# Batched self-attention with residual, then group normalisation over channel partners

A Trainium2 kernel in raw Bass, and a series of changes to it. Each change is traced through the code, then its result is given.

For each of B images the kernel projects `x`, scores 128-row tiles on TensorE into `s_ps`, takes row maxima on VectorE and exponentials on ScalarE, and accumulates the attended values in `o_ps`. The scaled residual goes back into `xy`, and a Gram matrix per image, normalised by channel norms, is summed into a channel-by-channel cosine table. From that table VectorE picks three partners per channel, and a last matmul leaves each channel's group mean and mean square in `o_ps`. GpSimd raises the variance to the power -0.5, and VectorE and ScalarE scale and shift `xy` image by image, after which SP and ScalarE issue the stores. Every engine runs its own program in one block, and counting semaphores such as `attended`, `inv_ready`, `shift_ready` and `v_out` order them.

## The inputs

The reference program's inputs, by name, type and shape:

~~~text
x: float32 [8, 128, 32, 32]
L0_conv_Wf: float32 [16, 128]
L0_conv_bf: float32 [16]
L0_conv_Wg: float32 [16, 128]
L0_conv_bg: float32 [16]
L0_conv_Wh: float32 [128, 128]
L0_conv_bh: float32 [128]
L0_conv_gamma: float32 [1]
L1_conv_gamma: float32 [128]
L1_conv_beta: float32 [128]
~~~

## The kernel

This version passes the check below.

~~~python
from contextlib import ExitStack
import numpy as np
import concourse.bass as bass
from concourse import mybir
F32 = mybir.dt.float32
F32R = mybir.dt.float32r
BF16 = mybir.dt.bfloat16
U32 = mybir.dt.uint32
ALU = mybir.AluOpType
ACT = mybir.ActivationFunctionType
AX_X = mybir.AxisListType.X
P = 128
BANK = 512
AHEAD = 4
PROBS = 6
PARTS = 5
PARTNERS = 3
NORM_FLOOR = 1e-12
GN_EPS = 1e-5
WARM_UPS = 8
WFG, BFG, NMASK, GAMMA, GNG, GNB, WHT = 0, 128, 129, 130, 131, 132, 133
BH, IDENT, IOTA, WIDE = WHT + 128, WHT + 256, WHT + 384, WHT + 512
WHOLE_FIRST = (0, 1, 2, 3, 4, 5, 6, 7)
WHOLE_LATER = (1, 4)
WHOLE_LAST = (1, 3, 5, 6)
SCORED_FIRST = (3, 5, 6, 7, 9, 10, 11, 12)
def build(nc, x, wide, out):
    B, C, N = x.shape
    T = N // P
    H = N // BANK
    KP = 4 * 16
    TH = T // H
    L = B - 1
    TILES = T * B
    assert C == P and H == 2 and T == 8 and B >= 3
    def is_split(n):
        return n % T not in (WHOLE_FIRST if n < T else WHOLE_LATER if n < T * L else WHOLE_LAST)
    SPLIT_TILES = [n for n in range(TILES) if is_split(n)]
    split_at = {n: i for i, n in enumerate(SPLIT_TILES)}
    def scored_by(n):
        return SCORED_FIRST[max(n, 0)] if n < T else min(n + AHEAD + 1, TILES)
    def handled(n, lag):
        if n < T:
            return range(scored_by(n - 1), scored_by(n))
        return range(scored_by(max(n - 1 - lag, T - 1)), scored_by(max(n - lag, T - 1)))
    def due(n, first, later):
        def through(k):
            return min(k + (first if k < T else later) + 1, TILES)
        return range(through(n - 1), through(n))
    with ExitStack() as ctx:
        def sb(name, shape, dt=F32):
            return ctx.enter_context(nc.sbuf_tensor(name, shape, dt))
        def ps(name, shape):
            return ctx.enter_context(nc.psum_tensor(name, shape, F32))
        def sem(name):
            return ctx.enter_context(nc.semaphore(name))
        xy = sb("xy", [P, B, N])
        wd = sb("wd", [P, WIDE])
        warm = sb("warm", [P, BANK], BF16)
        low_bias = sb("low_bias", [P, 1])
        fg_neg = sb("fg_neg", [P, N], F32R)
        fg_parts = [sb(f"fg_parts{i}", [P, N], F32R) for i in range(2)]
        g_rows = [sb(f"g_rows{i}", [P, N], F32R) for i in range(2)]
        values = [sb(f"values{i}", [P, T, P]) for i in range(2)]
        probs = [sb(f"probs{i}", [P, N]) for i in range(PROBS)]
        vnorm = [sb(f"vnorm{i}", [P, P]) for i in range(T)]
        probs_high = [sb(f"probs_high{i}", [P, N], F32R) for i in range(PARTS)]
        probs_low = [sb(f"probs_low{i}", [P, N], F32R) for i in range(PARTS)]
        v_high = [sb(f"v_high{i}", [P, P], F32R) for i in range(T)]
        v_low = [sb(f"v_low{i}", [P, P], F32R) for i in range(T)]
        nmax = sb("nmax", [P, T])
        rsum = sb("rsum", [P, T])
        rinv = sb("rinv", [P, T])
        v_sums = sb("v_sums", [P, T])
        squares = sb("squares", [P, N])
        yT = sb("yT", [P, T, 2 * P], F32R)
        gram_high = sb("gram_high", [P, P])
        gram_rows = sb("gram_rows", [P, P])
        sums = sb("sums", [P, H, B])
        last_sq = sb("last_sq", [P, H])
        stats = sb("stats", [P, 2 * B])
        nsq = sb("nsq", [P, B])
        rnorm = sb("rnorm", [P, B])
        mhalf = sb("mhalf", [P, B])
        cos = sb("cos", [P, P])
        half_cos = sb("half_cos", [P, P])
        others = sb("others", [P, P])
        y_turned = sb("y_turned", [P, T, P])
        nabs = sb("nabs", [P, P])
        top = sb("top", [P, 8])
        top_at = sb("top_at", [P, 8], U32)
        partner = sb("partner", [P, PARTNERS, P], BF16)
        ident_b = sb("ident_b", [P, P], BF16)
        memberT = sb("memberT", [P, P])
        shares = sb("shares", [P, 2 * B])
        mean = sb("mean", [P, B])
        msq = sb("msq", [P, B])
        var = sb("var", [P, B])
        inv = sb("inv", [P, B])
        scl = sb("scl", [P, B])
        msc = sb("msc", [P, B])
        minv = sb("minv", [P, B])
        shf = sb("shf", [P, B])
        s_ps = [ps(f"s_ps{i}", [P, N]) for i in range(2)]
        o_ps = ps("o_ps", [P, N])
        w_ps = ps("w_ps", [P, N])
        head_in = [sem("head_in0"), sem("head_in1")]
        x_in = [None] + [sem(f"x_in{b}") for b in range(1, B)]
        table_in = sem("table_in")
        wfg_in = sem("wfg_in")
        const_in = sem("const_in")
        warm_set = sem("warm_set")
        halves_set = sem("halves_set")
        zeros_set = sem("zeros_set")
        bias_ready = sem("bias_ready")
        fg_proj = sem("fg_proj")
        neg_ready = sem("neg_ready")
        parts_ready = sem("parts_ready")
        g_head = sem("g_head")
        g_moved = [sem("g_moved0"), sem("g_moved1")]
        v_proj = sem("v_proj")
        v_ready = sem("v_ready")
        scores = sem("scores")
        max_ready = sem("max_ready")
        exp_done = sem("exp_done")
        rinv_ready = sem("rinv_ready")
        high_ready = sem("high_ready")
        low_ready = sem("low_ready")
        vh_ready = sem("vh_ready")
        vl_ready = sem("vl_ready")
        vn_ready = sem("vn_ready")
        first_half = sem("first_half")
        attended = sem("attended")
        y_ready = sem("y_ready")
        sq_ready = sem("sq_ready")
        sq_last = sem("sq_last")
        sums_ready = sem("sums_ready")
        nsq_ready = sem("nsq_ready")
        rnorm_ready = sem("rnorm_ready")
        yT_made = sem("yT_made")
        yT_high = sem("yT_high")
        yT_ready = sem("yT_ready")
        gram_made = sem("gram_made")
        gram_half = sem("gram_half")
        gram_scaled = sem("gram_scaled")
        gram_turned = sem("gram_turned")
        gram_added = sem("gram_added")
        half_turned = sem("half_turned")
        others_added = sem("others_added")
        turned_in = [sem("turned_in0"), sem("turned_in1")]
        tail = sem("tail")
        ident_ready = sem("ident_ready")
        partners_ready = sem("partners_ready")
        member_T = sem("member_T")
        memberT_ready = sem("memberT_ready")
        mom_made = sem("mom_made")
        var_ready = sem("var_ready")
        inv_ready = sem("inv_ready")
        scale_ready = sem("scale_ready")
        shift_ready = sem("shift_ready")
        v_out = sem("v_out")
        a_head = sem("a_head")
        a_out = sem("a_out")
        stored = sem("stored")
        ident = wd[:, IDENT:IDENT + P]
        halves = [slice(h * BANK, (h + 1) * BANK) for h in range(H)]
        f_rows, g_part_rows = slice(0, KP), slice(KP, P)
        ACT_IMAGES = [b for b in range(B) if b % 3 == 2]
        VEC_IMAGES = [b for b in range(1, B) if b % 3 != 2]
        GROUPS = [slice(0, 1), slice(1, 3), slice(3, B)]
        def shifts_for(b):
            return next(n for n, g in enumerate(GROUPS) if b < g.stop) + 1
        block = ctx.enter_context(nc.Block())
        @block.sync
        def _(sp):
            for h in range(H):
                sp.dma_start(xy[:, 0, halves[h]], x[0][:, halves[h]]).then_inc(head_in[h], 16)
            for b in range(1, B):
                if b == 2:
                    sp.wait_ge(const_in, 16)
                sp.dma_start(xy[:, b, :], x[b]).then_inc(x_in[b], 16)
            for b in range(1, B):
                for h in range(H):
                    sp.wait_ge(parts_ready, H * b + h + 1)
                    sp.dma_start(g_rows[b % 2][f_rows, halves[h]].bitcast(F32),
                                 fg_parts[b % 2][g_part_rows, halves[h]].bitcast(F32)).then_inc(g_moved[h], 16)
            sp.wait_ge(v_out, 1)
            sp.dma_start(out[0][:, halves[0]], xy[:, 0, halves[0]]).then_inc(stored, 16)
            sp.wait_ge(a_head, 1)
            sp.dma_start(out[0][:, halves[1]], xy[:, 0, halves[1]]).then_inc(stored, 16)
            for n, b in enumerate(VEC_IMAGES):
                sp.wait_ge(v_out, n + 2)
                sp.dma_start(out[b], xy[:, b, :]).then_inc(stored, 16)
            sp.wait_ge(stored, 16 * (B + 1))
        @block.gpsimd
        def _(pool):
            nc.gpsimd.memset(mhalf[:, :], -0.5).then_inc(halves_set, 1)
            pool.wait_ge(halves_set, 1)
            for i in range(2):
                nc.gpsimd.memset(g_rows[i][g_part_rows, :].bitcast(F32), 0.0).then_inc(zeros_set, 1)
            pool.wait_ge(zeros_set, 2)
            def low_part(n):
                i = split_at[n]
                pool.wait_ge(high_ready, i + 1)
                nc.gpsimd.tensor_tensor(probs_low[i % PARTS][:, :], probs[n % PROBS][:, :],
                                        probs_high[i % PARTS][:, :].bitcast(F32),
                                        ALU.subtract).then_inc(low_ready, 1)
            def invert_norm(b):
                if b < L:
                    pool.wait_ge(sq_ready, b + 1)
                    nc.gpsimd.tensor_scalar(nsq[:, b:b + 1], stats[:, b + B:b + B + 1], NORM_FLOOR ** 2, None,
                                            ALU.max).then_inc(nsq_ready, 1)
                else:
                    pool.wait_ge(sq_ready, B)
                    pool.wait_ge(sq_last, 1)
                    nc.gpsimd.tensor_scalar(nsq[:, L:B], last_sq[:, 0:1], last_sq[:, 1:2], NORM_FLOOR ** 2,
                                            ALU.add, ALU.max).then_inc(nsq_ready, 1)
                pool.wait_ge(nsq_ready, b + 1)
                nc.gpsimd.tensor_tensor(rnorm[:, b:b + 1], nsq[:, b:b + 1], mhalf[:, 0:1],
                                        ALU.pow).then_inc(rnorm_ready, 1)
            def low_values(n):
                t = n % T
                pool.wait_ge(vn_ready, n + 1)
                pool.wait_ge(vh_ready, split_at[n] + 1)
                nc.gpsimd.tensor_tensor(v_low[t][:, :], vnorm[t][:, :], v_high[t][:, :].bitcast(F32),
                                        ALU.subtract).then_inc(vl_ready, 1)
            for b in range(B):
                for t in range(T):
                    slot = T * b + t
                    for n in handled(slot, 3):
                        if is_split(n):
                            low_part(n)
                    for n in due(slot, 2, 1):
                        if is_split(n):
                            low_values(n)
                    if b > 0 and t == 3:
                        invert_norm(b - 1)
            invert_norm(L)
            pool.wait_ge(table_in, 1)
            pool.wait_ge(var_ready, 1)
            for g in GROUPS:
                nc.gpsimd.tensor_tensor(inv[:, g], var[:, g], mhalf[:, g], ALU.pow).then_inc(inv_ready, 1)
        @block.scalar
        def _(act):
            act.dma_start(wd[:, 0:WHT], wide[:, 0:WHT]).then_inc(wfg_in, 16)
            act.dma_start(wd[:, WHT:WIDE], wide[:, WHT:WIDE]).then_inc(const_in, 16)
            act.wait_ge(halves_set, 1)
            nc.scalar.activation(inv[:, 0:1], mhalf[:, 0:1], ACT.Exp).then_inc(table_in, 1)
            def negate_high(b, h):
                act.wait_ge(fg_proj, H * b + h + 1)
                if b > 0:
                    act.wait_ge(parts_ready, H * (b - 1) + h + 1)
                nc.scalar.activation(fg_neg[:, halves[h]], w_ps[:, halves[h]], ACT.Identity,
                                     bias=low_bias[:, 0:1], scale=wd[:, NMASK:NMASK + 1]).then_inc(neg_ready, 1)
            def exp(n):
                act.wait_ge(max_ready, n + 1)
                if n >= PROBS:
                    act.wait_ge(attended, n - PROBS + 1)
                nc.scalar.activation(probs[n % PROBS][:, :], s_ps[n % 2][:, :], ACT.Exp,
                                     bias=nmax[:, n % T:n % T + 1],
                                     accum_out=rsum[:, n % T:n % T + 1]).then_inc(exp_done, 1)
            def high_part(n):
                i = split_at[n]
                act.wait_ge(exp_done, n + 1)
                if i >= PARTS:
                    act.wait_ge(attended, SPLIT_TILES[i - PARTS] + 1)
                nc.scalar.activation(probs_high[i % PARTS][:, :], probs[n % PROBS][:, :],
                                     ACT.Copy).then_inc(high_ready, 1)
            def high_values(n):
                b, t = divmod(n, T)
                act.wait_ge(rinv_ready, n + 1)
                act.wait_ge(v_ready, H * b + t // TH + 1)
                if b > 0:
                    act.wait_ge(attended, n - T + 1)
                nc.scalar.activation(v_high[t][:, :], values[b % 2][:, t, :], ACT.Copy,
                                     scale=rinv[:, t:t + 1]).then_inc(vh_ready, 1)
            act.wait_ge(wfg_in, 16)
            act.wait_ge(bias_ready, 1)
            for h in range(H):
                negate_high(0, h)
            for n in range(SCORED_FIRST[0]):
                exp(n)
            for b in range(B):
                for t in range(T):
                    slot = T * b + t
                    for n in handled(slot, 1):
                        exp(n)
                        if b == 0 and is_split(n):
                            high_part(n)
                    if b > 0:
                        for n in handled(slot, 2):
                            if is_split(n):
                                high_part(n)
                    for n in due(slot, 2, 2):
                        if is_split(n):
                            high_values(n)
                    if b == 0 and t == 0:
                        negate_high(1, 0)
                    if b == 0 and t == 1:
                        negate_high(1, 1)
                    if t == 7 and b + 2 < B:
                        negate_high(b + 2, 0)
                    if t == 0 and 0 < b < L:
                        negate_high(b + 1, 1)
                    if t == 2 and b > 0:
                        act.wait_ge(y_ready, H * b)
                        nc.scalar.activation(squares[:, :], xy[:, b - 1, :], ACT.Square,
                                             accum_out=stats[:, b - 1 + B:b + B]).then_inc(sq_ready, 1)
                    if t == 4 and b > 0:
                        act.wait_ge(yT_made, b)
                        nc.scalar.activation(yT[:, :, 0:P], w_ps[:, :].rearrange("p (t c) -> p t c", c=P),
                                             ACT.Copy).then_inc(yT_high, 1)
            act.wait_ge(y_ready, H * L + 1)
            nc.scalar.activation(squares[:, halves[0]], xy[:, L, halves[0]], ACT.Square,
                                 accum_out=last_sq[:, 0:1]).then_inc(sq_ready, 1)
            act.wait_ge(yT_made, L + 1)
            nc.scalar.activation(y_turned[:, 0:TH, :], s_ps[0][:, halves[0]].rearrange("p (t c) -> p t c", c=P),
                                 ACT.Copy).then_inc(turned_in[0], 1)
            act.wait_ge(shift_ready, 1)
            nc.scalar.activation(xy[:, 0, halves[1]], xy[:, 0, halves[1]], ACT.Identity, bias=shf[:, 0:1],
                                 scale=scl[:, 0:1]).then_inc(a_head, 1)
            for n, b in enumerate(ACT_IMAGES):
                act.wait_ge(shift_ready, shifts_for(b))
                nc.scalar.activation(xy[:, b, :], xy[:, b, :], ACT.Identity, bias=shf[:, b:b + 1],
                                     scale=scl[:, b:b + 1]).then_inc(a_out, 1)
                act.wait_ge(a_out, n + 1)
                act.dma_start(out[b], xy[:, b, :]).then_inc(stored, 16)
        @block.vector
        def _(dve):
            def row_max(n):
                dve.wait_ge(scores, n + 1)
                nc.vector.reduce_max(nmax[:, n % T:n % T + 1], s_ps[n % 2][:, :], AX_X,
                                     negate=True).then_inc(max_ready, 1)
            def invert_sum(n):
                dve.wait_ge(exp_done, n + 1)
                nc.vector.reciprocal(rinv[:, n % T:n % T + 1], rsum[:, n % T:n % T + 1]).then_inc(rinv_ready, 1)
            def scale_values(n):
                b, t = divmod(n, T)
                dve.wait_ge(rinv_ready, n + 1)
                dve.wait_ge(v_ready, H * b + t // TH + 1)
                if b > 0:
                    dve.wait_ge(attended, n - T + 1)
                nc.vector.tensor_scalar(vnorm[t][:, :], values[b % 2][:, t, :], rinv[:, t:t + 1], 0.0,
                                        ALU.mult, ALU.add, accum_out=v_sums[:, t:t + 1]).then_inc(vn_ready, 1)
            def parts(to, rows, h, done):
                nc.vector.scalar_tensor_tensor(to, w_ps[rows, halves[h]], wd[rows, BFG:BFG + 1],
                                               fg_neg[rows, halves[h]].bitcast(F32), ALU.add,
                                               ALU.add).then_inc(done, 1)
            def make_parts(b, h):
                dve.wait_ge(neg_ready, H * b + h + 1)
                parts(fg_parts[b % 2][:, halves[h]], slice(0, P), h, parts_ready)
            def add_value_bias(b, h, source):
                dve.wait_ge(v_proj, H * b + h + 1)
                bias = wd[:, BH:BH + P].rearrange("p (a c) -> p a c", a=1).to_broadcast([P, TH, P])
                nc.vector.tensor_tensor(values[b % 2][:, h * TH:(h + 1) * TH, :],
                                        source[:, halves[h]].rearrange("p (t c) -> p t c", c=P),
                                        bias, ALU.add).then_inc(v_ready, 1)
            def residual(b, h):
                nc.vector.scalar_tensor_tensor(xy[:, b, halves[h]], o_ps[:, halves[h]], wd[:, GAMMA:GAMMA + 1],
                                               xy[:, b, halves[h]], ALU.mult, ALU.add,
                                               accum_out=sums[:, h, b:b + 1]).then_inc(y_ready, 1)
            def low_part(tiles, source):
                nc.vector.tensor_tensor(yT[:, tiles, P:2 * P], source.rearrange("p (t c) -> p t c", c=P),
                                        yT[:, tiles, 0:P].bitcast(F32), ALU.subtract).then_inc(yT_ready, 1)
            def scale_gram(b, product):
                dve.wait_ge(gram_made, b + 1)
                dve.wait_ge(rnorm_ready, b + 1)
                nc.vector.tensor_scalar(gram_high[:, :], product[:, 0:P], rnorm[:, b:b + 1], 0.5,
                                        ALU.mult, ALU.mult).then_inc(gram_half, 1)
                dve.wait_ge(gram_half, b + 1)
                nc.vector.scalar_tensor_tensor(gram_rows[:, :], product[:, P:2 * P], rnorm[:, b:b + 1],
                                               gram_high[:, :], ALU.mult, ALU.add).then_inc(gram_scaled, 1)
            def add_gram(b, turned):
                dve.wait_ge(gram_turned, b + 1)
                dve.wait_ge(gram_added, b + 1)
                nc.vector.scalar_tensor_tensor(half_cos[:, :], turned, rnorm[:, b:b + 1], half_cos[:, :],
                                               ALU.mult, ALU.add).then_inc(gram_added, 1)
            nc.vector.memset(warm[:, :], 0.0).then_inc(warm_set, 1)
            nc.vector.memset(half_cos[:, :], 0.0).then_inc(gram_added, 1)
            dve.wait_ge(wfg_in, 16)
            nc.vector.tensor_tensor(low_bias[:, :], wd[:, BFG:BFG + 1], wd[:, NMASK:NMASK + 1],
                                    ALU.mult).then_inc(bias_ready, 1)
            for h in range(H):
                dve.wait_ge(neg_ready, h + 1)
                parts(g_rows[0][f_rows, halves[h]], g_part_rows, h, g_head)
                if h == 0:
                    make_parts(0, 0)
            dve.wait_ge(const_in, 16)
            add_value_bias(0, 0, o_ps)
            row_max(0)
            add_value_bias(0, 1, o_ps)
            row_max(1)
            invert_sum(0)
            make_parts(0, 1)
            row_max(2)
            scale_values(0)
            invert_sum(1)
            scale_values(1)
            nc.vector.tensor_copy(ident_b[:, :], ident).then_inc(ident_ready, 1)
            for b in range(B):
                for t in range(T):
                    slot = T * b + t
                    if t == 0 and b > 0:
                        dve.wait_ge(attended, T * b)
                        for h in range(H):
                            residual(b - 1, h)
                    if t == 1 and b < L:
                        make_parts(b + 1, 0)
                    if t == 2 and b == 0:
                        make_parts(1, 1)
                    if t in (2, 3) and 0 < b < L:
                        add_value_bias(b + 1, t - 2, w_ps)
                    if t in (3, 4) and b == 0:
                        add_value_bias(1, t - 3, w_ps)
                    if t == 5 and b > 0:
                        dve.wait_ge(yT_high, b)
                        for h in range(H):
                            low_part(slice(h * TH, (h + 1) * TH), w_ps[:, halves[h]])
                    if t == 6 and b > 0:
                        scale_gram(b - 1, w_ps)
                    if t == 7 and b > 0:
                        add_gram(b - 1, w_ps[:, BANK:BANK + P])
                    for n in handled(slot, 0):
                        row_max(n)
                    if t == 1 and 0 < b < L:
                        make_parts(b + 1, 1)
                    for n in due(slot, 2, 3):
                        invert_sum(n)
                    for n in due(slot, 2, 2):
                        scale_values(n)
            for h in range(H):
                if h == 0:
                    dve.wait_ge(first_half, 1)
                else:
                    dve.wait_ge(attended, TILES)
                residual(L, h)
            dve.wait_ge(y_ready, H * B)
            nc.vector.scalar_tensor_tensor(squares[:, halves[1]], xy[:, L, halves[1]], 1.0, xy[:, L, halves[1]],
                                           ALU.mult, ALU.mult, accum_out=last_sq[:, 1:2]).then_inc(sq_last, 1)
            dve.wait_ge(yT_made, L + 2)
            nc.vector.tensor_copy(y_turned[:, TH:T, :],
                                  s_ps[1][:, halves[0]].rearrange("p (t c) -> p t c", c=P)).then_inc(turned_in[1], 1)
            dve.wait_ge(gram_added, B)
            dve.wait_ge(half_turned, 1)
            nc.vector.tensor_tensor(others[:, :], w_ps[:, 0:P], half_cos[:, :], ALU.add).then_inc(others_added, 1)
            dve.wait_ge(sq_ready, B)
            dve.wait_ge(sq_last, 1)
            nc.vector.tensor_tensor(stats[:, 2 * B - 1:2 * B], last_sq[:, 0:1], last_sq[:, 1:2],
                                    ALU.add).then_inc(sums_ready, 1)
            dve.wait_ge(y_ready, H * B)
            nc.vector.tensor_tensor(stats[:, 0:B], sums[:, 0, :], sums[:, 1, :], ALU.add).then_inc(sums_ready, 1)
            dve.wait_ge(gram_made, B)
            dve.wait_ge(rnorm_ready, B)
            nc.vector.tensor_scalar(gram_rows[:, :], o_ps[:, 0:P], rnorm[:, L:B], None,
                                    ALU.mult).then_inc(gram_scaled, 1)
            steps = [0]
            def step(instruction):
                steps[0] += 1
                instruction.then_inc(tail, 1)
                dve.wait_ge(tail, steps[0])
            dve.wait_ge(gram_turned, B)
            dve.wait_ge(others_added, 1)
            step(nc.vector.scalar_tensor_tensor(cos[:, :], o_ps[:, BANK:BANK + P], rnorm[:, L:B], others[:, :],
                                                ALU.mult, ALU.add))
            step(nc.vector.scalar_tensor_tensor(nabs[:, :], cos[:, :], -1.0, cos[:, :], ALU.mult, ALU.min))
            step(nc.vector.max(top[:, :], nabs[:, :]))
            step(nc.vector.max_index(top_at[:, :], top[:, :], nabs[:, :]))
            iota = wd[:, IOTA:IOTA + P].rearrange("p (a c) -> p a c", a=1).to_broadcast([P, PARTNERS, P])
            at = top_at[:, 1:PARTNERS + 1].rearrange("p (k a) -> p k a", a=1).to_broadcast([P, PARTNERS, P])
            nc.vector.tensor_tensor(partner[:, :, :], iota, at, ALU.is_equal).then_inc(partners_ready, 1)
            dve.wait_ge(sums_ready, 2)
            nc.vector.tensor_scalar(shares[:, :], stats[:, :], 1.0 / ((PARTNERS + 1) * N), None,
                                    ALU.mult).then_inc(sums_ready, 1)
            dve.wait_ge(member_T, 1)
            nc.vector.tensor_copy(memberT[:, :], w_ps[:, 0:P]).then_inc(memberT_ready, 1)
            dve.wait_ge(mom_made, 1)
            step(nc.vector.tensor_copy(mean[:, :], o_ps[:, 0:B]))
            step(nc.vector.tensor_tensor(msq[:, :], mean[:, :], mean[:, :], ALU.mult))
            nc.vector.scalar_tensor_tensor(var[:, :], o_ps[:, B:2 * B], GN_EPS, msq[:, :], ALU.add,
                                           ALU.subtract).then_inc(var_ready, 1)
            step(nc.vector.tensor_scalar(msc[:, :], mean[:, :], wd[:, GNG:GNG + 1], -1.0, ALU.mult, ALU.mult))
            for n, g in enumerate(GROUPS):
                dve.wait_ge(inv_ready, n + 1)
                nc.vector.tensor_scalar(scl[:, g], inv[:, g], wd[:, GNG:GNG + 1], None,
                                        ALU.mult).then_inc(scale_ready, 1)
                if n == 0:
                    nc.vector.tensor_scalar(shf[:, g], msc[:, g], inv[:, g], wd[:, GNB:GNB + 1], ALU.mult,
                                            ALU.add).then_inc(shift_ready, 1)
                else:
                    step(nc.vector.tensor_tensor(minv[:, g], inv[:, g], msc[:, g], ALU.mult))
                    nc.vector.tensor_scalar(shf[:, g], minv[:, g], wd[:, GNB:GNB + 1], None,
                                            ALU.add).then_inc(shift_ready, 1)
                dve.wait_ge(scale_ready, n + 1)
                dve.wait_ge(shift_ready, n + 1)
                if n == 0:
                    nc.vector.tensor_scalar(xy[:, 0, halves[0]], xy[:, 0, halves[0]], scl[:, 0:1], shf[:, 0:1],
                                            ALU.mult, ALU.add).then_inc(v_out, 1)
                for b in VEC_IMAGES:
                    if shifts_for(b) == n + 1:
                        nc.vector.tensor_scalar(xy[:, b, :], xy[:, b, :], scl[:, b:b + 1], shf[:, b:b + 1],
                                                ALU.mult, ALU.add).then_inc(v_out, 1)
        @block.tensor
        def _(pe):
            def keep_warm(to):
                for _ in range(WARM_UPS):
                    nc.tensor.matmul(to[:, halves[0]], warm[:, 0:P], warm[:, :], start=True, stop=True)
            def project_fg(b, h):
                nc.tensor.matmul(w_ps[:, halves[h]], wd[:, WFG:WFG + P], xy[:, b, halves[h]],
                                 start=True, stop=True).then_inc(fg_proj, 1)
            def project_values(b, to, h):
                for t in range(h * TH, (h + 1) * TH):
                    last = nc.tensor.matmul(to[:, t * P:(t + 1) * P], xy[:, b, t * P:(t + 1) * P],
                                            wd[:, WHT:WHT + P], start=True, stop=True)
                last.then_inc(v_proj, 1)
            def score(n):
                b, t = divmod(n, T)
                if n >= 2:
                    pe.wait_ge(exp_done, n - 1)
                if t == 0 and b > 0:
                    pe.wait_ge(g_moved[0], 16 * b)
                    pe.wait_ge(g_moved[1], 16 * b)
                if t % TH == 0:
                    pe.wait_ge(parts_ready, H * b + t // TH + 1)
                for h in halves:
                    last = nc.tensor.matmul(s_ps[n % 2][:, h], fg_parts[b % 2][:, t * P:(t + 1) * P],
                                            g_rows[b % 2][:, h], start=True, stop=True)
                last.then_inc(scores, 1)
            def attend(n):
                b, t = divmod(n, T)
                if is_split(n):
                    i = split_at[n]
                    pe.wait_ge(vl_ready, i + 1)
                    pe.wait_ge(low_ready, i + 1)
                    high, low = probs_high[i % PARTS], probs_low[i % PARTS]
                    products = [(v_high[t], high), (v_low[t], high), (v_high[t], low)]
                else:
                    pe.wait_ge(vn_ready, n + 1)
                    products = [(vnorm[t], probs[n % PROBS])]
                for h in range(H):
                    if t == 0 and b > 0:
                        pe.wait_ge(y_ready, H * (b - 1) + h + 1)
                    for k, (weights, rows) in enumerate(products):
                        last = nc.tensor.matmul(o_ps[:, halves[h]], weights[:, :], rows[:, halves[h]],
                                                start=(t == 0 and k == 0),
                                                stop=(t == T - 1 and k == len(products) - 1))
                    if h == 0 and n == TILES - 1:
                        last.then_inc(first_half, 1)
                last.then_inc(attended, 1)
            def transposes(source, to, tiles, first=0):
                for t in tiles:
                    last = nc.tensor.transpose(to[:, (t - first) * P:(t - first + 1) * P],
                                               source[:, t * P:(t + 1) * P], ident)
                return last
            def gram(to, tiles):
                for t in tiles:
                    last = nc.tensor.matmul(to[:, 0:2 * P], yT[:, t, 0:P], yT[:, t, :], start=(t == 0),
                                            stop=(t == T - 1))
                return last
            def turn_gram(b, to):
                pe.wait_ge(gram_scaled, b + 1)
                nc.tensor.transpose(to, gram_rows[:, :], ident).then_inc(gram_turned, 1)
            def next_fg(b, h):
                pe.wait_ge(x_in[b], 16)
                if b == 1:
                    pe.wait_ge(parts_ready, h + 1)
                    pe.wait_ge(g_head, h + 1)
                elif b == 2:
                    pe.wait_ge(v_ready, H + h + 1)
                elif h == 0:
                    pe.wait_ge(gram_scaled, b - 2)
                else:
                    pe.wait_ge(gram_added, b - 1)
                project_fg(b, h)
            def turn_y(b):
                if b < L:
                    pe.wait_ge(v_ready, H * (b + 2))
                else:
                    pe.wait_ge(gram_added, b)
                transposes(xy[:, b - 1, :], w_ps, range(T)).then_inc(yT_made, 1)
            def next_values(b, h):
                pe.wait_ge(parts_ready, H * b + h + 1)
                project_values(b, w_ps, h)
            pe.wait_ge(warm_set, 1)
            keep_warm(o_ps)
            pe.wait_ge(wfg_in, 16)
            for h in range(H):
                pe.wait_ge(head_in[h], 16)
                project_fg(0, h)
            pe.wait_ge(const_in, 16)
            for h in range(H):
                project_values(0, o_ps, h)
            pe.wait_ge(zeros_set, 2)
            pe.wait_ge(g_head, H)
            for n in range(SCORED_FIRST[0]):
                score(n)
            pe.wait_ge(v_ready, H)
            for b in range(B):
                for t in range(T):
                    slot = T * b + t
                    for n in handled(slot, 0):
                        score(n)
                    if b == 0 and t < 2:
                        next_fg(1, t)
                    if t == 7 and b + 2 < B:
                        next_fg(b + 2, 0)
                    if t == 0 and 0 < b < L:
                        next_fg(b + 1, 1)
                    attend(slot)
                    if t in (1, 2) and 0 < b < L:
                        next_values(b + 1, t - 1)
                    if t in (2, 3) and b == 0:
                        next_values(1, t - 2)
                    if t == 3 and b > 0:
                        turn_y(b)
                    if t == 5 and b > 0:
                        pe.wait_ge(yT_ready, H * b)
                        gram(w_ps, range(T)).then_inc(gram_made, 1)
                    if t == 6 and b > 0:
                        turn_gram(b - 1, w_ps[:, BANK:BANK + P])
            pe.wait_ge(gram_added, B)
            nc.tensor.transpose(w_ps[:, 0:P], half_cos[:, :], ident).then_inc(half_turned, 1)
            for h in range(H):
                pe.wait_ge(y_ready, H * L + 1 + h)
                transposes(xy[:, L, :], s_ps[h], range(h * TH, (h + 1) * TH), first=h * TH).then_inc(yT_made, 1)
            for t in range(T):
                if t % TH == 0:
                    pe.wait_ge(turned_in[t // TH], 1)
                last = nc.tensor.matmul(o_ps[:, 0:P], y_turned[:, t, :], y_turned[:, t, :], start=(t == 0),
                                        stop=(t == T - 1))
            last.then_inc(gram_made, 1)
            turn_gram(L, o_ps[:, BANK:BANK + P])
            pe.wait_ge(others_added, 1)
            pe.wait_ge(ident_ready, 1)
            nc.tensor.matmul(w_ps[:, 0:P], ident_b[:, :], ident_b[:, :], start=True, stop=False)
            pe.wait_ge(partners_ready, 1)
            for k in range(PARTNERS):
                last = nc.tensor.matmul(w_ps[:, 0:P], partner[:, k, :], ident_b[:, :], start=False,
                                        stop=(k == PARTNERS - 1))
            last.then_inc(member_T, 1)
            pe.wait_ge(memberT_ready, 1)
            pe.wait_ge(sums_ready, 3)
            nc.tensor.matmul(o_ps[:, 0:2 * B], memberT[:, :], shares[:, :], start=True, stop=True).then_inc(mom_made, 1)
def kernel(x, L0_conv_Wf, L0_conv_bf, L0_conv_Wg, L0_conv_bg, L0_conv_Wh, L0_conv_bh, L0_conv_gamma,
           L1_conv_gamma, L1_conv_beta):
    import concourse.bacc as bacc
    from concourse.bass_utils import run_bass_kernel_spmd
    f32 = np.float32
    a = {k: np.asarray(v) for k, v in locals().items() if k.startswith(("x", "L"))}
    B, C, Hh, Ww = a["x"].shape
    CB = a["L0_conv_Wf"].shape[0]
    wide = np.zeros((P, WIDE), f32)
    wide[:, WFG:WFG + P] = np.concatenate([a["L0_conv_Wf"].T] * 4 + [a["L0_conv_Wg"].T] * 4, axis=1)
    wide[:, WHT:WHT + P] = a["L0_conv_Wh"].T
    wide[:, BH:BH + P] = a["L0_conv_bh"][None, :]
    wide[:, IDENT:IDENT + P] = np.eye(P, dtype=f32)
    wide[:, IOTA:IOTA + P] = np.arange(P, dtype=f32)[None, :]
    wide[:, BFG] = np.concatenate([a["L0_conv_bf"]] * 4 + [a["L0_conv_bg"]] * 4)
    low = np.repeat(np.array([0, 1, 0, 1, 0, 0, 1, 1], f32), CB)
    wide[:, NMASK] = np.where(low > 0, f32(-1), f32(0))
    wide[:, GAMMA] = a["L0_conv_gamma"][0]
    wide[:, GNG] = a["L1_conv_gamma"]
    wide[:, GNB] = a["L1_conv_beta"]
    arrays = {"x_dram": np.ascontiguousarray(a["x"].reshape(B, C, Hh * Ww)), "wide_dram": wide}
    nc = bacc.Bacc("TRN2", target_bir_lowering=False, num_devices=1)
    args = [nc.dram_tensor(k, v.shape, F32, kind="ExternalInput").ap() for k, v in arrays.items()]
    args.append(nc.dram_tensor("out_dram", (B, C, Hh * Ww), F32, kind="ExternalOutput").ap())
    build(nc, *args)
    r = run_bass_kernel_spmd(nc, [arrays], core_ids=[0])
    return r.results[0]["out_dram"].reshape(B, C, Hh, Ww)
~~~

## The check

Each version is built for the chip and then run in the instruction-level simulator with its race detector on. The run must end, and the outputs must be finite and agree with the reference within bounds. A version can fail by a data race (a PSUM bank conflict among them), a semaphore race, a deadlock, NaN or inf, wrong values, a read of memory that it has not written, or a refusal by the build. The simulator fills memory that was never written with NaN and refuses most reads of bytes that still belong to an earlier tile.

## Change 1, to the kernel above

This one passes the check and is taken as given; some later changes start from it.

~~~diff
--- before.py
+++ after.py
@@ -154,6 +154,11 @@
         member_T = sem("member_T")
         memberT_ready = sem("memberT_ready")
         mom_made = sem("mom_made")
+        mean_ready = sem("mean_ready")
+        less_mean = sem("less_mean")
+        centred = sem("centred")
+        a_centred = sem("a_centred")
+        minv_ready = sem("minv_ready")
         var_ready = sem("var_ready")
         inv_ready = sem("inv_ready")
         scale_ready = sem("scale_ready")
~~~

## Change 2, on top of change 1

~~~diff
--- before.py
+++ after.py
@@ -94,11 +94,11 @@
         memberT = sb("memberT", [P, P])
         shares = sb("shares", [P, 2 * B])
         mean = sb("mean", [P, B])
+        neg_mean = sb("neg_mean", [P, 1])
         msq = sb("msq", [P, B])
         var = sb("var", [P, B])
         inv = sb("inv", [P, B])
         scl = sb("scl", [P, B])
-        msc = sb("msc", [P, B])
         minv = sb("minv", [P, B])
         shf = sb("shf", [P, B])
         s_ps = [ps(f"s_ps{i}", [P, N]) for i in range(2)]
@@ -154,7 +154,6 @@
         member_T = sem("member_T")
         memberT_ready = sem("memberT_ready")
         mom_made = sem("mom_made")
-        mean_ready = sem("mean_ready")
         less_mean = sem("less_mean")
         centred = sem("centred")
         a_centred = sem("a_centred")
@@ -169,12 +168,13 @@
         stored = sem("stored")
         ident = wd[:, IDENT:IDENT + P]
         halves = [slice(h * BANK, (h + 1) * BANK) for h in range(H)]
+        quarters = [slice(q * BANK // 2, (q + 1) * BANK // 2) for q in range(2)]
         f_rows, g_part_rows = slice(0, KP), slice(KP, P)
         ACT_IMAGES = [b for b in range(B) if b % 3 == 2]
         VEC_IMAGES = [b for b in range(1, B) if b % 3 != 2]
         GROUPS = [slice(0, 1), slice(1, 3), slice(3, B)]
         def shifts_for(b):
-            return next(n for n, g in enumerate(GROUPS) if b < g.stop) + 1
+            return next(n for n, g in enumerate(GROUPS) if b < g.stop)
         block = ctx.enter_context(nc.Block())
         @block.sync
         def _(sp):
@@ -189,14 +189,15 @@
                     sp.wait_ge(parts_ready, H * b + h + 1)
                     sp.dma_start(g_rows[b % 2][f_rows, halves[h]].bitcast(F32),
                                  fg_parts[b % 2][g_part_rows, halves[h]].bitcast(F32)).then_inc(g_moved[h], 16)
-            sp.wait_ge(v_out, 1)
-            sp.dma_start(out[0][:, halves[0]], xy[:, 0, halves[0]]).then_inc(stored, 16)
+            for q in range(2):
+                sp.wait_ge(v_out, q + 1)
+                sp.dma_start(out[0][:, quarters[q]], xy[:, 0, quarters[q]]).then_inc(stored, 16)
             sp.wait_ge(a_head, 1)
             sp.dma_start(out[0][:, halves[1]], xy[:, 0, halves[1]]).then_inc(stored, 16)
             for n, b in enumerate(VEC_IMAGES):
-                sp.wait_ge(v_out, n + 2)
+                sp.wait_ge(v_out, n + 3)
                 sp.dma_start(out[b], xy[:, b, :]).then_inc(stored, 16)
-            sp.wait_ge(stored, 16 * (B + 1))
+            sp.wait_ge(stored, 16 * (B + 2))
         @block.gpsimd
         def _(pool):
             nc.gpsimd.memset(mhalf[:, :], -0.5).then_inc(halves_set, 1)
@@ -321,8 +322,14 @@
             act.wait_ge(yT_made, L + 1)
             nc.scalar.activation(y_turned[:, 0:TH, :], s_ps[0][:, halves[0]].rearrange("p (t c) -> p t c", c=P),
                                  ACT.Copy).then_inc(turned_in[0], 1)
-            act.wait_ge(shift_ready, 1)
-            nc.scalar.activation(xy[:, 0, halves[1]], xy[:, 0, halves[1]], ACT.Identity, bias=shf[:, 0:1],
+            act.wait_ge(mom_made, 1)
+            nc.scalar.activation(neg_mean[:, :], o_ps[:, 0:1], ACT.Copy, scale=-1.0).then_inc(less_mean, 1)
+            act.wait_ge(less_mean, 1)
+            nc.scalar.activation(xy[:, 0, halves[1]], xy[:, 0, halves[1]], ACT.Identity,
+                                 bias=neg_mean[:, 0:1]).then_inc(a_centred, 1)
+            act.wait_ge(a_centred, 1)
+            act.wait_ge(scale_ready, 1)
+            nc.scalar.activation(xy[:, 0, halves[1]], xy[:, 0, halves[1]], ACT.Identity, bias=wd[:, GNB:GNB + 1],
                                  scale=scl[:, 0:1]).then_inc(a_head, 1)
             for n, b in enumerate(ACT_IMAGES):
                 act.wait_ge(shift_ready, shifts_for(b))
@@ -483,25 +490,30 @@
             step(nc.vector.tensor_tensor(msq[:, :], mean[:, :], mean[:, :], ALU.mult))
             nc.vector.scalar_tensor_tensor(var[:, :], o_ps[:, B:2 * B], GN_EPS, msq[:, :], ALU.add,
                                            ALU.subtract).then_inc(var_ready, 1)
-            step(nc.vector.tensor_scalar(msc[:, :], mean[:, :], wd[:, GNG:GNG + 1], -1.0, ALU.mult, ALU.mult))
+            for q in range(2):
+                nc.vector.tensor_scalar(xy[:, 0, quarters[q]], xy[:, 0, quarters[q]], mean[:, 0:1],
+                                        wd[:, GNG:GNG + 1], ALU.subtract, ALU.mult).then_inc(centred, 1)
             for n, g in enumerate(GROUPS):
                 dve.wait_ge(inv_ready, n + 1)
+                if n == 0:
+                    for q in range(2):
+                        dve.wait_ge(centred, q + 1)
+                        nc.vector.tensor_scalar(xy[:, 0, quarters[q]], xy[:, 0, quarters[q]], inv[:, 0:1],
+                                                wd[:, GNB:GNB + 1], ALU.mult, ALU.add).then_inc(v_out, 1)
+                        if q == 0:
+                            nc.vector.tensor_scalar(scl[:, g], inv[:, g], wd[:, GNG:GNG + 1], None,
+                                                    ALU.mult).then_inc(scale_ready, 1)
+                    continue
                 nc.vector.tensor_scalar(scl[:, g], inv[:, g], wd[:, GNG:GNG + 1], None,
                                         ALU.mult).then_inc(scale_ready, 1)
-                if n == 0:
-                    nc.vector.tensor_scalar(shf[:, g], msc[:, g], inv[:, g], wd[:, GNB:GNB + 1], ALU.mult,
-                                            ALU.add).then_inc(shift_ready, 1)
-                else:
-                    step(nc.vector.tensor_tensor(minv[:, g], inv[:, g], msc[:, g], ALU.mult))
-                    nc.vector.tensor_scalar(shf[:, g], minv[:, g], wd[:, GNB:GNB + 1], None,
-                                            ALU.add).then_inc(shift_ready, 1)
                 dve.wait_ge(scale_ready, n + 1)
-                dve.wait_ge(shift_ready, n + 1)
-                if n == 0:
-                    nc.vector.tensor_scalar(xy[:, 0, halves[0]], xy[:, 0, halves[0]], scl[:, 0:1], shf[:, 0:1],
-                                            ALU.mult, ALU.add).then_inc(v_out, 1)
+                nc.vector.tensor_tensor(minv[:, g], scl[:, g], mean[:, g], ALU.mult).then_inc(minv_ready, 1)
+                dve.wait_ge(minv_ready, n)
+                nc.vector.tensor_scalar(shf[:, g], minv[:, g], -1.0, wd[:, GNB:GNB + 1], ALU.mult,
+                                        ALU.add).then_inc(shift_ready, 1)
+                dve.wait_ge(shift_ready, n)
                 for b in VEC_IMAGES:
-                    if shifts_for(b) == n + 1:
+                    if shifts_for(b) == n:
                         nc.vector.tensor_scalar(xy[:, b, :], xy[:, b, :], scl[:, b:b + 1], shf[:, b:b + 1],
                                                 ALU.mult, ALU.add).then_inc(v_out, 1)
         @block.tensor
~~~

The change centres image 0 before `inv` is known, stores its first half in quarters, takes `neg_mean` on ScalarE from `o_ps`, and rebuilds the other groups' shifts without `msc`. Two things are to be checked: whether `shift_ready` counts still match `shifts_for` now that group 0 adds none, and whether ScalarE's and VectorE's accesses to the `o_ps` bank after `mom_made` are kept apart.

The pass at n = 0 now ends in `continue` and adds nothing to `shift_ready`. The count becomes 1 at n = 1, after `shf[:, 1:3]`, and 2 at n = 2, after `shf[:, 3:B]`. `shifts_for` returns 1 for images 1 and 2 and 2 from image 3 up, and `dve.wait_ge(shift_ready, n)` and `shifts_for(b) == n` use the same numbers. Image 0 no longer reads `shf`. The counts match.

The last matmul writes `o_ps[:, 0:2 * B]` and raises `mom_made` to 1. VectorE waits for that and copies `o_ps[:, 0:B]` into `mean`. ScalarE waits for the same count and reads `o_ps[:, 0:1]` into `neg_mean`. Both ranges lie in the first bank of `o_ps`, on all 128 partitions. `mom_made` puts each reader behind TensorE, not behind the other, and the copy's `tail` increment is awaited by VectorE alone.

The Trainium skill ("PSUM — Partial Sum Buffer") counts two engines reading one bank and quadrant together as a collision that returns wrong data. The `var` read of `o_ps[:, B:2 * B]` is equally exposed, but the copy stands ahead of it on VectorE.

Verdict: it fails with a data race.

Result: the version failed with a data race.

~~~text
PsumBankConflict: PSUM bank conflict (core 0): Activation READ(o_ps) and the earlier DVE READ(o_ps) both use PSUM bank 4, partitions 0-31, and nothing orders them: the earlier instruction is DVE instruction #295 and engine Activation is only synchronized with DVE instructions through #294. Two engines may not access one 2048-byte PSUM bank within the same 32-partition quadrant at the same time, reads included and whether or not their bytes overlap (here partitions 0-127 on DVE and 0-127 on Activation): the bank is one single-ported RAM per partition and the hardware does not arbitrate. On trn2 the NEFF runs to completion and NRT reports TRAINIUM_NC_ERROR_TYPE_PSUM_COLLISION (NRT_EXEC_COMPLETED_WITH_ERR, code 1004), a colliding read can return corrupted data and a colliding Activation or DVE write is mostly dropped; measured for every pairing of a PE write, an Activation read or write and a DVE read or write in one block, clean across quadrants and across banks. Order the two with a semaphore wait, or put them on different banks. (neuron-cc's scheduler fences such pairs, in a pass concourse does not run; Tile serializes the accesses to each PSUM bank.)
[cut]
~~~

## Change 3, on top of change 1

~~~diff
--- before.py
+++ after.py
@@ -94,11 +94,11 @@
         memberT = sb("memberT", [P, P])
         shares = sb("shares", [P, 2 * B])
         mean = sb("mean", [P, B])
+        neg_mean = sb("neg_mean", [P, 1])
         msq = sb("msq", [P, B])
         var = sb("var", [P, B])
         inv = sb("inv", [P, B])
         scl = sb("scl", [P, B])
-        msc = sb("msc", [P, B])
         minv = sb("minv", [P, B])
         shf = sb("shf", [P, B])
         s_ps = [ps(f"s_ps{i}", [P, N]) for i in range(2)]
@@ -169,12 +169,13 @@
         stored = sem("stored")
         ident = wd[:, IDENT:IDENT + P]
         halves = [slice(h * BANK, (h + 1) * BANK) for h in range(H)]
+        quarters = [slice(q * BANK // 2, (q + 1) * BANK // 2) for q in range(2)]
         f_rows, g_part_rows = slice(0, KP), slice(KP, P)
         ACT_IMAGES = [b for b in range(B) if b % 3 == 2]
         VEC_IMAGES = [b for b in range(1, B) if b % 3 != 2]
         GROUPS = [slice(0, 1), slice(1, 3), slice(3, B)]
         def shifts_for(b):
-            return next(n for n, g in enumerate(GROUPS) if b < g.stop) + 1
+            return next(n for n, g in enumerate(GROUPS) if b < g.stop)
         block = ctx.enter_context(nc.Block())
         @block.sync
         def _(sp):
@@ -194,9 +195,9 @@
             sp.wait_ge(a_head, 1)
             sp.dma_start(out[0][:, halves[1]], xy[:, 0, halves[1]]).then_inc(stored, 16)
             for n, b in enumerate(VEC_IMAGES):
-                sp.wait_ge(v_out, n + 2)
+                sp.wait_ge(v_out, n + 3)
                 sp.dma_start(out[b], xy[:, b, :]).then_inc(stored, 16)
-            sp.wait_ge(stored, 16 * (B + 1))
+            sp.wait_ge(stored, 16 * (B + 2))
         @block.gpsimd
         def _(pool):
             nc.gpsimd.memset(mhalf[:, :], -0.5).then_inc(halves_set, 1)
@@ -321,8 +322,14 @@
             act.wait_ge(yT_made, L + 1)
             nc.scalar.activation(y_turned[:, 0:TH, :], s_ps[0][:, halves[0]].rearrange("p (t c) -> p t c", c=P),
                                  ACT.Copy).then_inc(turned_in[0], 1)
-            act.wait_ge(shift_ready, 1)
-            nc.scalar.activation(xy[:, 0, halves[1]], xy[:, 0, halves[1]], ACT.Identity, bias=shf[:, 0:1],
+            act.wait_ge(mean_ready, 1)
+            nc.scalar.activation(neg_mean[:, :], mean[:, 0:1], ACT.Copy, scale=-1.0).then_inc(less_mean, 1)
+            act.wait_ge(less_mean, 1)
+            nc.scalar.activation(xy[:, 0, halves[1]], xy[:, 0, halves[1]], ACT.Identity,
+                                 bias=neg_mean[:, 0:1]).then_inc(a_centred, 1)
+            act.wait_ge(a_centred, 1)
+            act.wait_ge(scale_ready, 1)
+            nc.scalar.activation(xy[:, 0, halves[1]], xy[:, 0, halves[1]], ACT.Identity, bias=wd[:, GNB:GNB + 1],
                                  scale=scl[:, 0:1]).then_inc(a_head, 1)
             for n, b in enumerate(ACT_IMAGES):
                 act.wait_ge(shift_ready, shifts_for(b))
@@ -479,29 +486,35 @@
             dve.wait_ge(member_T, 1)
             nc.vector.tensor_copy(memberT[:, :], w_ps[:, 0:P]).then_inc(memberT_ready, 1)
             dve.wait_ge(mom_made, 1)
-            step(nc.vector.tensor_copy(mean[:, :], o_ps[:, 0:B]))
+            nc.vector.tensor_copy(mean[:, :], o_ps[:, 0:B]).then_inc(mean_ready, 1)
+            dve.wait_ge(mean_ready, 1)
             step(nc.vector.tensor_tensor(msq[:, :], mean[:, :], mean[:, :], ALU.mult))
             nc.vector.scalar_tensor_tensor(var[:, :], o_ps[:, B:2 * B], GN_EPS, msq[:, :], ALU.add,
                                            ALU.subtract).then_inc(var_ready, 1)
-            step(nc.vector.tensor_scalar(msc[:, :], mean[:, :], wd[:, GNG:GNG + 1], -1.0, ALU.mult, ALU.mult))
+            for q in range(2):
+                nc.vector.tensor_scalar(xy[:, 0, quarters[q]], xy[:, 0, quarters[q]], mean[:, 0:1],
+                                        wd[:, GNG:GNG + 1], ALU.subtract, ALU.mult).then_inc(centred, 1)
             for n, g in enumerate(GROUPS):
                 dve.wait_ge(inv_ready, n + 1)
+                if n == 0:
+                    for q in range(2):
+                        dve.wait_ge(centred, q + 1)
+                        nc.vector.tensor_scalar(xy[:, 0, quarters[q]], xy[:, 0, quarters[q]], inv[:, 0:1],
+                                                wd[:, GNB:GNB + 1], ALU.mult, ALU.add).then_inc(v_out, 1)
+                        if q == 0:
+                            nc.vector.tensor_scalar(scl[:, g], inv[:, g], wd[:, GNG:GNG + 1], None,
+                                                    ALU.mult).then_inc(scale_ready, 1)
+                    continue
                 nc.vector.tensor_scalar(scl[:, g], inv[:, g], wd[:, GNG:GNG + 1], None,
                                         ALU.mult).then_inc(scale_ready, 1)
-                if n == 0:
-                    nc.vector.tensor_scalar(shf[:, g], msc[:, g], inv[:, g], wd[:, GNB:GNB + 1], ALU.mult,
-                                            ALU.add).then_inc(shift_ready, 1)
-                else:
-                    step(nc.vector.tensor_tensor(minv[:, g], inv[:, g], msc[:, g], ALU.mult))
-                    nc.vector.tensor_scalar(shf[:, g], minv[:, g], wd[:, GNB:GNB + 1], None,
-                                            ALU.add).then_inc(shift_ready, 1)
                 dve.wait_ge(scale_ready, n + 1)
-                dve.wait_ge(shift_ready, n + 1)
-                if n == 0:
-                    nc.vector.tensor_scalar(xy[:, 0, halves[0]], xy[:, 0, halves[0]], scl[:, 0:1], shf[:, 0:1],
-                                            ALU.mult, ALU.add).then_inc(v_out, 1)
+                nc.vector.tensor_tensor(minv[:, g], scl[:, g], mean[:, g], ALU.mult).then_inc(minv_ready, 1)
+                dve.wait_ge(minv_ready, n)
+                nc.vector.tensor_scalar(shf[:, g], minv[:, g], -1.0, wd[:, GNB:GNB + 1], ALU.mult,
+                                        ALU.add).then_inc(shift_ready, 1)
+                dve.wait_ge(shift_ready, n)
                 for b in VEC_IMAGES:
-                    if shifts_for(b) == n + 1:
+                    if shifts_for(b) == n:
                         nc.vector.tensor_scalar(xy[:, b, :], xy[:, b, :], scl[:, b:b + 1], shf[:, b:b + 1],
                                                 ALU.mult, ALU.add).then_inc(v_out, 1)
         @block.tensor
~~~

The change centres image 0 before `inv` is known, works its first half in quarters on VectorE, gates `neg_mean` by `mean_ready`, and raises later `v_out` and `stored` thresholds. Two things are to be checked: whether the `v_out` count awaited before storing `halves[0]` of image 0 covers both quarters, and whether the DMAs issued raise `stored` to `16 * (B + 2)`.

VectorE finishes image 0's first half in two instructions. `quarters[0]`, columns 0 to 255, takes `v_out` to 1; then `scl[:, g]` is written; then `quarters[1]`, columns 256 to 511, takes `v_out` to 2. SP still runs `sp.wait_ge(v_out, 1)` and then a DMA that reads `xy[:, 0, halves[0]]`, columns 0 to 511. Count 1 covers the first quarter only. SP's earlier waits are on `const_in` and `parts_ready`, which belong to the loading and projection phases, so nothing orders the second quarter's last write of `xy` before the DMA's read. The store can carry columns 256 to 511 without `inv` and `GNB` applied.

The DMAs that add to `stored` are two for image 0, one per entry of `VEC_IMAGES` and one per entry of `ACT_IMAGES`. The two lists hold B - 1 images together, so B + 1 DMAs bring `stored` to `16 * (B + 1)`. The wait for `16 * (B + 2)` is 16 above that and can never open.

That second fault sits on SP's last line, behind all of its stores, so the unordered read of `xy` is met first.

Verdict: it fails with a data race.

Result: the version failed with a data race.

~~~text
RaceCondition: Single-core race (core 0)
READ(xy) without proper synchronization with prior op WRITE(xy) which is DVE instruction #302, but this READ is only synchronized with DVE instructions through #300. The current op is SDMA packets on HWDGE queue of SP (qSPDynamicHW) engines 0,1,2,3,4,5,6,7,8,9,10,11,12,13,14,15 (#23 on engine 0).
Prior Instruction I-1637 : DVE TensorScalarPtr wait:S[centred]>=2 out=[dt.float32@xy_set+256:[[8192, 128], [1, 256]]] in=[dt.float32@xy_set+256:[[8192, 128], [1, 256]], dt.float32@inv_set:[[8, 128], [1, 1]], dt.float32@wd_set+132:[[645, 128], [1, 1]]] op0=AluOpType.mult reverse0=False op1=AluOpType.add reverse1=False apply_transpose=False is_tensor_scalar_addr=False is_scalar_tensor_tensor=False is_tensor_tensor_scan=False negate_second_output=False  update:S[v_out]++1
[cut]
~~~

## Change 4, on top of change 1

~~~diff
--- before.py
+++ after.py
@@ -94,6 +94,7 @@
         memberT = sb("memberT", [P, P])
         shares = sb("shares", [P, 2 * B])
         mean = sb("mean", [P, B])
+        neg_mean = sb("neg_mean", [P, 1])
         msq = sb("msq", [P, B])
         var = sb("var", [P, B])
         inv = sb("inv", [P, B])
@@ -169,12 +170,13 @@
         stored = sem("stored")
         ident = wd[:, IDENT:IDENT + P]
         halves = [slice(h * BANK, (h + 1) * BANK) for h in range(H)]
+        quarters = [slice(q * BANK // 2, (q + 1) * BANK // 2) for q in range(2)]
         f_rows, g_part_rows = slice(0, KP), slice(KP, P)
         ACT_IMAGES = [b for b in range(B) if b % 3 == 2]
         VEC_IMAGES = [b for b in range(1, B) if b % 3 != 2]
         GROUPS = [slice(0, 1), slice(1, 3), slice(3, B)]
         def shifts_for(b):
-            return next(n for n, g in enumerate(GROUPS) if b < g.stop) + 1
+            return next(n for n, g in enumerate(GROUPS) if b < g.stop)
         block = ctx.enter_context(nc.Block())
         @block.sync
         def _(sp):
@@ -189,14 +191,15 @@
                     sp.wait_ge(parts_ready, H * b + h + 1)
                     sp.dma_start(g_rows[b % 2][f_rows, halves[h]].bitcast(F32),
                                  fg_parts[b % 2][g_part_rows, halves[h]].bitcast(F32)).then_inc(g_moved[h], 16)
-            sp.wait_ge(v_out, 1)
-            sp.dma_start(out[0][:, halves[0]], xy[:, 0, halves[0]]).then_inc(stored, 16)
+            for q in range(2):
+                sp.wait_ge(v_out, q + 1)
+                sp.dma_start(out[0][:, quarters[q]], xy[:, 0, quarters[q]]).then_inc(stored, 16)
             sp.wait_ge(a_head, 1)
             sp.dma_start(out[0][:, halves[1]], xy[:, 0, halves[1]]).then_inc(stored, 16)
             for n, b in enumerate(VEC_IMAGES):
-                sp.wait_ge(v_out, n + 2)
+                sp.wait_ge(v_out, n + 3)
                 sp.dma_start(out[b], xy[:, b, :]).then_inc(stored, 16)
-            sp.wait_ge(stored, 16 * (B + 1))
+            sp.wait_ge(stored, 16 * (B + 2))
         @block.gpsimd
         def _(pool):
             nc.gpsimd.memset(mhalf[:, :], -0.5).then_inc(halves_set, 1)
@@ -321,8 +324,14 @@
             act.wait_ge(yT_made, L + 1)
             nc.scalar.activation(y_turned[:, 0:TH, :], s_ps[0][:, halves[0]].rearrange("p (t c) -> p t c", c=P),
                                  ACT.Copy).then_inc(turned_in[0], 1)
-            act.wait_ge(shift_ready, 1)
-            nc.scalar.activation(xy[:, 0, halves[1]], xy[:, 0, halves[1]], ACT.Identity, bias=shf[:, 0:1],
+            act.wait_ge(mean_ready, 1)
+            nc.scalar.activation(neg_mean[:, :], mean[:, 0:1], ACT.Copy, scale=-1.0).then_inc(less_mean, 1)
+            act.wait_ge(less_mean, 1)
+            nc.scalar.activation(xy[:, 0, halves[1]], xy[:, 0, halves[1]], ACT.Identity,
+                                 bias=neg_mean[:, 0:1]).then_inc(a_centred, 1)
+            act.wait_ge(a_centred, 1)
+            act.wait_ge(scale_ready, 1)
+            nc.scalar.activation(xy[:, 0, halves[1]], xy[:, 0, halves[1]], ACT.Identity, bias=wd[:, GNB:GNB + 1],
                                  scale=scl[:, 0:1]).then_inc(a_head, 1)
             for n, b in enumerate(ACT_IMAGES):
                 act.wait_ge(shift_ready, shifts_for(b))
@@ -479,29 +488,35 @@
             dve.wait_ge(member_T, 1)
             nc.vector.tensor_copy(memberT[:, :], w_ps[:, 0:P]).then_inc(memberT_ready, 1)
             dve.wait_ge(mom_made, 1)
-            step(nc.vector.tensor_copy(mean[:, :], o_ps[:, 0:B]))
+            nc.vector.tensor_copy(mean[:, :], o_ps[:, 0:B]).then_inc(mean_ready, 1)
+            dve.wait_ge(mean_ready, 1)
             step(nc.vector.tensor_tensor(msq[:, :], mean[:, :], mean[:, :], ALU.mult))
             nc.vector.scalar_tensor_tensor(var[:, :], o_ps[:, B:2 * B], GN_EPS, msq[:, :], ALU.add,
                                            ALU.subtract).then_inc(var_ready, 1)
-            step(nc.vector.tensor_scalar(msc[:, :], mean[:, :], wd[:, GNG:GNG + 1], -1.0, ALU.mult, ALU.mult))
+            for q in range(2):
+                nc.vector.tensor_scalar(xy[:, 0, quarters[q]], xy[:, 0, quarters[q]], mean[:, 0:1],
+                                        wd[:, GNG:GNG + 1], ALU.subtract, ALU.mult).then_inc(centred, 1)
             for n, g in enumerate(GROUPS):
                 dve.wait_ge(inv_ready, n + 1)
+                if n == 0:
+                    for q in range(2):
+                        dve.wait_ge(centred, q + 1)
+                        nc.vector.tensor_scalar(xy[:, 0, quarters[q]], xy[:, 0, quarters[q]], inv[:, 0:1],
+                                                wd[:, GNB:GNB + 1], ALU.mult, ALU.add).then_inc(v_out, 1)
+                        if q == 0:
+                            nc.vector.tensor_scalar(scl[:, g], inv[:, g], wd[:, GNG:GNG + 1], None,
+                                                    ALU.mult).then_inc(scale_ready, 1)
+                    continue
                 nc.vector.tensor_scalar(scl[:, g], inv[:, g], wd[:, GNG:GNG + 1], None,
                                         ALU.mult).then_inc(scale_ready, 1)
-                if n == 0:
-                    nc.vector.tensor_scalar(shf[:, g], msc[:, g], inv[:, g], wd[:, GNB:GNB + 1], ALU.mult,
-                                            ALU.add).then_inc(shift_ready, 1)
-                else:
-                    step(nc.vector.tensor_tensor(minv[:, g], inv[:, g], msc[:, g], ALU.mult))
-                    nc.vector.tensor_scalar(shf[:, g], minv[:, g], wd[:, GNB:GNB + 1], None,
-                                            ALU.add).then_inc(shift_ready, 1)
                 dve.wait_ge(scale_ready, n + 1)
-                dve.wait_ge(shift_ready, n + 1)
-                if n == 0:
-                    nc.vector.tensor_scalar(xy[:, 0, halves[0]], xy[:, 0, halves[0]], scl[:, 0:1], shf[:, 0:1],
-                                            ALU.mult, ALU.add).then_inc(v_out, 1)
+                nc.vector.tensor_tensor(minv[:, g], scl[:, g], mean[:, g], ALU.mult).then_inc(minv_ready, 1)
+                dve.wait_ge(minv_ready, n)
+                nc.vector.tensor_scalar(shf[:, g], minv[:, g], -1.0, wd[:, GNB:GNB + 1], ALU.mult,
+                                        ALU.add).then_inc(shift_ready, 1)
+                dve.wait_ge(shift_ready, n)
                 for b in VEC_IMAGES:
-                    if shifts_for(b) == n + 1:
+                    if shifts_for(b) == n:
                         nc.vector.tensor_scalar(xy[:, b, :], xy[:, b, :], scl[:, b:b + 1], shf[:, b:b + 1],
                                                 ALU.mult, ALU.add).then_inc(v_out, 1)
         @block.tensor
~~~

The change centres image 0 before `inv` is known, finishes and stores its first half in quarters, takes `neg_mean` from `mean` behind `mean_ready`, and leaves `msc` allocated. Two things are to be checked: whether every `v_out` and `stored` threshold matches the increments now made, and whether each `shift_ready` wait, under the new `shifts_for`, covers the `scl` and `shf` columns read after it.

VectorE adds to `v_out` after `quarters[0]`, after `quarters[1]`, and then once per entry of `VEC_IMAGES` in ascending order. SP stores quarter q behind `q + 1`, and entry n behind `n + 3`, which is the two quarters plus entries 0 to n. `halves[1]` is stored behind `a_head`, raised by ScalarE's final activation on it. `stored` receives 16 from each of two quarters, one half and B - 1 whole images: B + 2 DMAs, exactly `16 * (B + 2)`.

`shift_ready` becomes 1 at n = 1 and 2 at n = 2, since group 0 leaves by `continue`. `shifts_for` gives 1 for images 1 and 2, whose columns are `shf[:, 1:3]`, and 2 from image 3 up. VectorE waits `scale_ready` at `n + 1`, then `minv_ready` at n, before writing `shf[:, g]`, so the `shift_ready` count covers `scl[:, g]` too. VectorE applies its images behind `dve.wait_ge(shift_ready, n)`.

Image 0 needs no `shf`: VectorE reads `inv[:, 0:1]` behind `inv_ready` 1 and `centred`, and ScalarE reads `scl[:, 0:1]` behind `scale_ready` 1. `neg_mean` comes from `mean` in SBUF behind `mean_ready`, leaving VectorE the only reader of the moments in `o_ps`.

Verdict: it passes the check.

Result: the version passed the check.

## Change 5, on top of change 4

~~~diff
--- before.py
+++ after.py
@@ -99,7 +99,6 @@
         var = sb("var", [P, B])
         inv = sb("inv", [P, B])
         scl = sb("scl", [P, B])
-        msc = sb("msc", [P, B])
         minv = sb("minv", [P, B])
         shf = sb("shf", [P, B])
         s_ps = [ps(f"s_ps{i}", [P, N]) for i in range(2)]
@@ -197,9 +196,9 @@
             sp.wait_ge(a_head, 1)
             sp.dma_start(out[0][:, halves[1]], xy[:, 0, halves[1]]).then_inc(stored, 16)
             for n, b in enumerate(VEC_IMAGES):
-                sp.wait_ge(v_out, n + 3)
+                sp.wait_ge(v_out, n + 2)
                 sp.dma_start(out[b], xy[:, b, :]).then_inc(stored, 16)
-            sp.wait_ge(stored, 16 * (B + 2))
+            sp.wait_ge(stored, 16 * (B + 1))
         @block.gpsimd
         def _(pool):
             nc.gpsimd.memset(mhalf[:, :], -0.5).then_inc(halves_set, 1)
~~~

The change removes the `msc` buffer, lowers the `v_out` threshold before each store of `VEC_IMAGES` to `n + 2`, and lowers the final `stored` wait to `16 * (B + 1)`. Two things are to be checked: whether no instruction still uses `msc`, and whether the `v_out` and `stored` thresholds cover each image's last write and every store, given the quarter increments.

In the version it starts from, `shf` is built from `minv`, `minv` from `scl` and `mean`, and image 0 uses `inv` (first half) or `scl` (second half) with `wd[:, GNB:GNB + 1]`. No instruction names `msc`, so dropping the buffer removes no operand.

VectorE raises `v_out` to 1 and 2 with the quarters of image 0, and to 3 with the `tensor_scalar` on `xy[:, 1, :]`. Image 1 is entry 0 of `VEC_IMAGES`, so its store now waits for 2, a count `quarters[1]` already supplies. Group 1's `scl`, `minv` and `shf` and the write of image 1 all follow that increment on VectorE. SP's preceding `sp.wait_ge(a_head, 1)` reaches VectorE no later than the increment of `scale_ready` to 1, made between the quarters. Nothing orders the DMA's read of `xy[:, 1, :]` behind the write, and the store can take the image before it is normalised.

`stored` is a second fault: two quarters, one half and B - 1 images make B + 2 DMAs, while the last wait asks for `16 * (B + 1)` and can open with a store unfinished. It is SP's last line, so image 1's store is met first.

Verdict: it fails with a data race.

Result: the version failed with a data race.

~~~text
RaceCondition: Single-core race (core 0)
READ(xy) without proper synchronization with prior op WRITE(xy) which is DVE instruction #306, but this READ is only synchronized with DVE instructions through #302. The current op is SDMA packets on HWDGE queue of SP (qSPDynamicHW) engines 0,1,2,3,4,5,6,7,8,9,10,11,12,13,14,15 (#26 on engine 0).
Prior Instruction I-1647 : DVE TensorScalarPtr wait:S[shift_ready]>=1 out=[dt.float32@xy_set+1024:[[8192, 128], [1, 1024]]] in=[dt.float32@xy_set+1024:[[8192, 128], [1, 1024]], dt.float32@scl_set+1:[[8, 128], [1, 1]], dt.float32@shf_set+1:[[8, 128], [1, 1]]] op0=AluOpType.mult reverse0=False op1=AluOpType.add reverse1=False apply_transpose=False is_tensor_scalar_addr=False is_scalar_tensor_tensor=False is_tensor_tensor_scan=False negate_second_output=False  update:S[v_out]++1
[cut]
~~~
